# A change to a kernel

A Trainium2 kernel in Tile for eight cores. Each change is traced through the code before it is run; then its result is given, and at the end why.

## The inputs

From the reference program:

~~~python
kernel_name = 'mk_seq_preln_d1_jaxref_r8_a8cc95'
~~~

The reference program's inputs, by name, type and shape, before any split over the cores:

~~~text
L0_attn_x: bfloat16 [1, 2048, 256]
L0_attn_w_qkv: bfloat16 [384, 256]
L0_attn_w_proj: bfloat16 [256, 256]
L0_attn_q_gain: bfloat16 [16]
L0_ffn_w_router: bfloat16 [256, 8]
L0_ffn_w1: bfloat16 [8, 256, 176]
L0_ffn_w2: bfloat16 [8, 176, 256]
L0_ffn_w3: bfloat16 [8, 256, 176]
L0_ffn_ws1: bfloat16 [256, 352]
L0_ffn_ws2: bfloat16 [352, 256]
L0_ffn_ws3: bfloat16 [256, 352]
~~~

## The kernel

This version passes the check below. Parts that the changes do not touch are left out, as marked.

~~~python
import numpy as np
import ml_dtypes
import concourse.bass as bass
import concourse.tile as tile
from concourse import mybir
F32 = mybir.dt.float32
BF16 = mybir.dt.bfloat16
F16 = mybir.dt.float16
ACT = mybir.ActivationFunctionType
ALU = mybir.AluOpType
AX = mybir.AxisListType
T, D, H, KV, HD = 2048, 256, 16, 4, 16
E, F, FS = 8, 176, 352
HID = E * F + FS
NHT = 14
NR = 11
RMS_EPS = 1.1920929e-07
LN_EPS = 1e-5
SHIFT = 10.0
GMAX = 2.4
NEG = -30000.0
class Bank:
    def __init__(self, cls):
        self.cls, self.idx, self.left = cls, None, 0
class Direct:
    def __init__(self):
        self.turn = 0
    def op(self, eng, dur, fn, r=(), w=(), banks=(), pr=0.0, cols=0):
        for b in banks:
            if b.idx is None:
                b.idx = 3 + self.turn
                self.turn = (self.turn + 1) % 3
        fn()
class Sched:
    LAT = {"PE": 0, "DVE": 70, "ACT": 95, "POOL": 70}
    def __init__(self, nm, ns):
        self.ops, self.writer, self.readers = [], {}, {}
        self.free = {"m": list(range(nm)), "s": list(range(ns))}
        self.at, self.warm, self.first, self.guard = {}, None, 1e9, None
    def load(self, name, t):
        self.at[name] = t
    def op(self, eng, dur, fn, r=(), w=(), banks=(), pr=0.0, cols=0):
        o = dict(eng=eng, dur=dur, fn=fn, pr=(pr, len(self.ops)), deps={}, t0=0, banks=list(banks), cols=cols, end=None, attn=False, give=None, stop=False)
        for x in r:
            if x in self.writer:
                o["deps"][self.writer[x]] = True
            if x in self.at:
                o["t0"] = max(o["t0"], self.at[x])
            self.readers.setdefault(x, []).append(len(self.ops))
        for x in list(w) + list(banks):
# ... lines 51 to 55 left out
            for k in self.readers.get(x, ()):
                if k != len(self.ops):
                    o["deps"].setdefault(k, False)
            self.writer[x], self.readers[x] = len(self.ops), []
        for b in banks:
            b.left += 1
        self.ops.append(o)
    def run(self):
        now = {"PE": 0.0, "DVE": 0.0, "ACT": 0.0, "POOL": 0.0}
        todo = {e: [k for k, o in enumerate(self.ops) if o["eng"] == e] for e in now}
        order, ticks, release, held = [], {}, [], False
        t = 0.0
        while any(todo.values()):
# ... lines 69 to 74 left out
            if self.guard and not held and g is not None:
                held = True
                order.append((t, (self.guard, None)))
                for e in ("PE", "DVE", "ACT"):
# ... lines 79 to 119 left out
                            ticks[tk] = ticks.get(tk, 0) + 128
                            nxt.append(now[e])
                            order.append((t, (self.warm, self.free["s"][-1])))
                    continue
                o = self.ops[best]
                todo[e].remove(best)
                for b in o["banks"]:
                    if b.idx is None:
                        b.idx = self.free[b.cls].pop(0)
                dur = o["dur"]
                if e == "PE":
                    tk = int(t // 3413)
                    dur = dur / (2.0 if ticks.get(tk - 1, 0) >= 3060 else 1.2)
                    ticks[tk] = ticks.get(tk, 0) + o["cols"]
                if o["stop"]:
                    self.warm = None
                if o["attn"]:
                    self.first = min(self.first, t)
                o["end"] = now[e] = t + dur
                nxt.append(now[e])
                order.append((t, best))
                if o["give"]:
                    release.append((now[e] + 200, o["give"]))
                    nxt.append(now[e] + 200)
                for b in o["banks"]:
                    b.left -= 1
                    if b.left == 0:
                        release.append((now[e], b))
                        nxt.append(now[e])
            nxt = [q for q in nxt if q > t]
            assert nxt or not any(todo.values()), "scheduler stuck"
            if nxt:
                t = min(nxt)
        for _, k in sorted(order, key=lambda q: q[0]):
            if isinstance(k, tuple):
                k[0](*([] if k[1] is None else [k[1]]))
            else:
                self.ops[k]["fn"]()
        return max(o["end"] for o in self.ops)
def input_shard_spec():
    return {}
def _rope():
    inv = (np.float32(1.0) / np.float32(10000.0) ** (np.arange(0, HD, 2, dtype=np.float32) / np.float32(HD))).astype(np.float32)
    fr = np.outer(np.arange(T, dtype=np.float32), inv).astype(np.float32)
    c, s = np.cos(fr).astype(np.float32), np.sin(fr).astype(np.float32)
    return np.concatenate([c, c, s, -s], axis=1)
def kernel(tc, ins, outs):
    nc = tc.nc
    out = outs[0]
    x = ins["L0_attn_x"][0]
    wqkv, wproj, gain = ins["L0_attn_w_qkv"], ins["L0_attn_w_proj"], ins["L0_attn_q_gain"]
    wr, w1, w2, w3 = ins["L0_ffn_w_router"], ins["L0_ffn_w1"], ins["L0_ffn_w2"], ins["L0_ffn_w3"]
    ws1, ws2, ws3 = ins["L0_ffn_ws1"], ins["L0_ffn_ws2"], ins["L0_ffn_ws3"]
    rope = _rope()
    qtab_np = np.ascontiguousarray(rope.reshape(2, 128, 8, 32).transpose(2, 1, 0, 3))
    ma = np.zeros((8, 128, 128), np.float16)
    mb = np.zeros((128, 4, 16), np.float16)
    kk = np.arange(128)
    for c in range(8):
        for j in range(16):
            ma[c, j] = np.where(kk > 8 * j + c, NEG, 0.0)
    for j in range(16):
        mb[j, :, j] = 1.0
    sel = np.zeros((8, NR * 128), ml_dtypes.bfloat16)
    for e in range(E):
        sel[e, e * F:(e + 1) * F] = 1.0
    ktab_np = rope.reshape(8, 2, 128, 32).transpose(0, 2, 1, 3)
    blob = np.concatenate([qtab_np.reshape(8, 128, 64), ktab_np.reshape(8, 128, 64), np.ascontiguousarray(ma).view(np.float32).reshape(8, 128, 64)], axis=2)
    blob_d = nc.inline_tensor(np.ascontiguousarray(blob), name="blob_c")
    sel_d = nc.inline_tensor(sel, name="sel_c")
    cid = np.concatenate([np.eye(128, dtype=np.float16).view(np.uint16), np.eye(128).astype(ml_dtypes.bfloat16).view(np.uint16),
                          mb.reshape(128, 64).view(np.uint16)], axis=1)
    cid_d = nc.inline_tensor(cid.view(np.float16), name="cid_c")
    idf_d = nc.inline_tensor(np.eye(128, dtype=np.float32), name="idf_c")
    from contextlib import ExitStack
    ET = mybir.EngineType
    with ExitStack() as st:
        cst = st.enter_context(tc.tile_pool(name="cst", bufs=1))
        psp = st.enter_context(tc.tile_pool(name="psp", bufs=1, space=bass.MemoryType.PSUM))
        NS, NM = 2, 3
        ps = [psp.tile([128, 1024], F32, name=f"ps{i}") for i in range(NS)]
        pm = [psp.tile([128, 512], F32, name=f"pm{i}") for i in range(NM)]
        pm.append(psp.tile([128, 512], F32, name="pm3"))
        pm += [ps[1][:, 0:512], ps[1][:, 512:1024]]
        py = pm[3][:, 0:272].rearrange("p (h d) -> p h d", h=16)
        w_sb = cst.tile([128, 3, 256], BF16, name="w_sb")
        x_k = cst.tile([128, 2, 256], BF16, name="x_k")
        x_own = cst.tile([128, 2, 256], BF16, name="x_own")
        cids = cst.tile([128, 320], F16, name="cids")
        idh = cids[:, 0:128]
        idb = cids[:, 128:256].bitcast(BF16)
        mbs = cids[:, 256:320].rearrange("p (g j) -> p g j", g=4)
        idf = cst.tile([128, 128], F32, name="idf")
        blob = cst.tile([128, 192], F32, name="blob")
        qtab = blob[:, 0:64].rearrange("p (b d) -> p b d", b=2)
        ktab = blob[:, 64:128].rearrange("p (b d) -> p b d", b=2)
        mas = blob[:, 128:192].bitcast(F16)
        gq = cst.tile([128, 16], BF16, name="gq")
        wp_sb = cst.tile([128, 2, 256], BF16, name="wp_sb")
        wr_sb = cst.tile([128, 2, 8], BF16, name="wr_sb")
        sel_sb = cst.tile([128, NR * 128], BF16, name="sel_sb")
        w1_sb = cst.tile([128, 2, NHT * 128], BF16, name="w1_sb")
        w3_sb = cst.tile([128, 2, NHT * 128], BF16, name="w3_sb")
        w2_sb = cst.tile([128, NHT, 256], BF16, name="w2_sb")
        wv = wqkv.rearrange("(t p) d -> p t d", p=128)
        xv = x.rearrange("(b p c) d -> c p b d", b=2, p=128, c=8)
        with tc.manual_schedule(engines={ET.SP}):
            nc.sync.dma_start(out=w_sb[:, 2, :], in_=wv[:, 2, :])
            pid = nc.scalar.partition_id()
            nc.sync.dma_start(out=cids[:], in_=cid_d[:, :])
            nc.scalar.dma_start(out=x_k[:], in_=x.rearrange("(c i p) d -> c p i d", c=8, i=2, p=128)[bass.ds(pid, 1)].rearrange("o p i d -> (o p) i d"))
            nc.sync.dma_start(out=w_sb[:, 0:2, :], in_=wv[:, 0:2, :])
            nc.sync.dma_start(out=gq[:], in_=gain[:].partition_broadcast(128))
            pid_s = nc.sync.partition_id()
            nc.sync.dma_start(out=blob[:], in_=blob_d[bass.ds(pid_s, 1)].rearrange("o p k -> (o p) k"))
            nc.sync.dma_start(out=x_own[:], in_=xv[bass.ds(pid_s, 1)].rearrange("o p b d -> (o p) b d"))
        S = Sched(NM, NS)
        for name, t in dict(w_k=2240, cids=2660, w_q=3170, x_k=3750, gq=3730, blob=5200, x_own=5760, wp=15500, wr=16500, idf=17000, sel=17500, wm=31000).items():
            S.load(name, t)
        uid = [0]
        def T(shape, dt=F32):
            uid[0] += 1
            return cst.tile(shape, dt, name=f"t{uid[0]}")
        def V(bank, shape, dt=F32):
            t = (ps if bank.cls == "s" else pm)[bank.idx]
            ap = t[:] if dt == F32 else t[:].bitcast(dt)
            n = 1
            for q in shape:
                n *= q
            ap = ap[:, 0:n]
            if len(shape) == 1:
                return ap
            names = "abcd"[:len(shape)]
            return ap.rearrange(f"p ({' '.join(names)}) -> p {' '.join(names)}", **dict(zip(names[1:], shape[1:])))
        def dve(n, fn, mode=1, **kw):
            S.op("DVE", 66 + n / (0.96 * mode), fn, **kw)
        def act(n, fn, psum=True, ptr=0, **kw):
            S.op("ACT", (50 if psum else 93) + 0.833 * n + 93 * ptr, fn, **kw)
        def pool(dur, fn, **kw):
            S.op("POOL", dur, fn, **kw)
        def pe(cols, fn, kpart=1.0, **kw):
            S.op("PE", sum(max(c, 30) for c in cols), fn, cols=sum(cols) * kpart, **kw)
        v, a, p, te = nc.vector, nc.scalar, nc.gpsimd, nc.tensor
        tt, ts, stt = v.tensor_tensor, v.tensor_scalar, v.scalar_tensor_tensor
        def table(name, w, **kw):
            S.op("ACT", 1283, lambda: a.preload_act_table_set(name), w=w, **kw)
        def rsqrt(o, n, name, pr, tab="tab6", bias=0.0, br=()):
            act(n, lambda: a.activation(out=o, in_=o, func=ACT.Ln, bias=bias), psum=False, r=[name, tab] + list(br), w=[name], pr=pr)
            act(n, lambda: a.activation(out=o, in_=o, func=ACT.Exp, scale=-0.5), psum=False, r=[name, tab], w=[name], pr=pr)
        ones = T([128, 128], BF16)
        ks, vs, kts = T([128, 256], F16), T([128, 136], F16), T([128, 256], F16)
        scrap = T([1, 16], F16)
        kva, vva = T([128, 8, 256], F16), T([128, 8, 136], F16)
        qpad = [T([128, 4, 4, 32], F16) for _ in range(2)]
        QTb = [[T([128, 4, 128], F16) for _ in range(4)] for _ in range(2)]
        pdiag = [T([128, 16, 128], F16) for _ in range(8)]
        pfull = [T([128, 16, 128], F16) for _ in range(3)]
        xkT, xoT = T([128, 2, 256], F16), T([128, 2, 256], F16)
        WT = [T([128, 2, 128], BF16) for _ in range(3)]
# ... lines 279 to 297 left out
        for h in range(4):
            dve(256, lambda h=h: v.memset(QTb[0][h][:], 0.0), w=[f"QTb0{h}"], pr=-50)
        pool(450, lambda: p.memset(qpad[0][:], 0.0), w=["qpad0"], pr=-50)
        pool(450, lambda: p.memset(qpad[1][:], 0.0), w=["qpad1"], pr=-50)
        pool(1600, lambda: (p.memset(cb[0][:], 0.0), p.memset(cb[1][:], 0.0), p.memset(sel_sb[:], 0.0)), w=["cb0", "cb1", "sel0"], pr=-8)
        class Ternary:
            def __init__(self, src, n, nm, tok, pr, diag_act=True, late=0, split=False):
# ... lines 305 to 309 left out
                if split:
                    junk = T([128, 128], BF16)
                    for i in range(q2):
                        act(128, lambda i=i: a.activation(out=junk[:], in_=sv[:, i, :], func=ACT.Abs, accum_out=sf[:, i:i + 1]), psum=False, ptr=1, r=[tok], w=[nm + "sf"], pr=pr)
                else:
                    dve(256 * n, lambda: v.tensor_reduce(out=sf[:], in_=sv, axis=AX.X, op=ALU.add, apply_absolute_value=True), r=[tok], w=[nm + "sf"], pr=pr)
                dve(4, lambda: ts(out=sb[:], in0=sf[:], scalar1=1.0 / 128, scalar2=1e-8, op0=ALU.mult, op1=ALU.max), r=[nm + "sf"], w=[nm + "sb"], pr=pr)
                dve(12, lambda: tt(out=s3[:], in0=sb[:, None, :].to_broadcast([128, 3, q2]), in1=c3[:, 0:3, None].to_broadcast([128, 3, q2]), op=ALU.mult), r=[nm + "sb", "c3"], w=[nm + "s3"], pr=pr)
                for i in range(q2):
                    pi = pr + late * (i // 2)
                    on_pool = split and i >= 2
                    E_ = p.tensor_scalar if on_pool else ts
# ... lines 322 to 335 left out
            def transpose(self, bank, u, pr):
                def f():
                    pt = V(bank, (2, 128))
                    for k in range(2):
                        te.matmul(out=pt[:, k, :], lhsT=self.a[:, 2 * u + k, :], rhs=self.dg[:, 2 * u + k, :], start=True, stop=False)
                        te.matmul(out=pt[:, k, :], lhsT=self.q[:, 2 * u + k, :], rhs=self.dg[:, 2 * u + k, :], start=False, stop=True)
                pe([128] * 4, f, r=[f"{self.nm}{x}{2 * u + k}" for x in "aqd" for k in range(2)], banks=[bank], pr=pr)
        def w_rows(tn, t, pr, u=0, cp="ACT"):
            bk = Bank("m")
            tn.transpose(bk, u, pr)
            if cp == "ACT":
                act(256, lambda: a.copy(out=WT[t][:], in_=V(bk, (2, 128))), banks=[bk], w=[f"WT{t}"], pr=pr)
            else:
                dve(256, lambda: v.tensor_copy(out=WT[t][:], in_=V(bk, (2, 128))), banks=[bk], w=[f"WT{t}"], pr=pr)
        def centred(src, tok, mv, dst, cols, nm, pr, cp, prc=None):
# ... lines 351 to 354 left out
            bx = Bank("m")
            pe([128] * 2, lambda: [te.transpose(out=V(bx, (2, 128), F16)[:, k, :], in_=xc[:, 128 * k:128 * (k + 1)], identity=idh) for k in range(2)],
               r=[nm + "xc", "cids"], banks=[bx], pr=pr)
            f = lambda e_: (lambda: e_(out=dst[:, :, cols], in_=V(bx, (2, 128), F16)))
# ... lines 359 to 362 left out
        def rope_ops(eng, dst, src, tab, n, hh, nm, r, w, banks, pr, tabtok):
            ra, rb = T([128, n, hh, 16]), T([128, n, hh, 16])
            N = n * hh * 16
            cc = tab[:, :, None, 0:16].to_broadcast([128, n, hh, 16])
            s1 = tab[:, :, None, 16:24].to_broadcast([128, n, hh, 8])
            s2 = tab[:, :, None, 24:32].to_broadcast([128, n, hh, 8])
            E_ = {"DVE": v, "POOL": p}[eng]
            d = (lambda q: 66 + q / 0.96) if eng == "DVE" else (lambda q: 140 + 2.11 * q)
            S.op(eng, d(N), lambda: E_.tensor_tensor(out=ra[:], in0=src(), in1=cc, op=ALU.mult), r=r + [tabtok], w=[nm + "ra"], banks=banks, pr=pr)
            S.op(eng, d(N / 2), lambda: E_.tensor_tensor(out=rb[:, :, :, 0:8], in0=src()[:, :, :, 8:16], in1=s1, op=ALU.mult), r=r + [tabtok], w=[nm + "rb1"], banks=banks, pr=pr)
            S.op(eng, d(N / 2), lambda: E_.tensor_tensor(out=rb[:, :, :, 8:16], in0=src()[:, :, :, 0:8], in1=s2, op=ALU.mult), r=r + [tabtok], w=[nm + "rb2"], banks=banks, pr=pr)
            S.op(eng, d(N), lambda: E_.tensor_tensor(out=dst, in0=ra[:], in1=rb[:], op=ALU.add), r=[nm + "ra", nm + "rb1", nm + "rb2"], w=w, pr=pr)
        def kv_own(pr):
            nm = "k"
            mv, ev, ss = T([128, 2, 2]), T([128, 2]), T([128, 2, 5])
            for t in range(2):
                centred(x_k[:, t, :], "x_k", mv[:, t, :], xkT, slice(128 * t, 128 * t + 128), f"kb{t}", pr, ("ACT", "DVE")[t])
            dve(300, lambda: rv.append(nc.values_load(flg[0:1, 0:1], engines=[ET.PE, ET.Activation, ET.DVE, ET.Pool, ET.SP], min_val=0, max_val=1)), r=["flg", "WT2", "kb1xT"], w=["rv"], pr=-45)
            bk = Bank("m")
            o = lambda: V(bk, (2, 128))
            def mm(t):
                for k in range(2):
                    te.matmul(out=o()[:, t, :], lhsT=xkT[:, k, 128 * t:128 * (t + 1)], rhs=WT[2][:, k, :], start=(t == k == 0), stop=(k == 1), skip_group_check=True)
            for t in range(2):
                pe([128] * 2, lambda t=t: mm(t), r=[f"kb{t}xT", "WT2"], banks=[bk], pr=pr)
# ... lines 388 to 399 left out
            kt = Bank("m")
            pe([128] * 2, lambda: [te.transpose(out=V(kt, (2, 128), F16)[:, i, :], in_=ks[:, 128 * i:128 * (i + 1)], identity=idh) for i in range(2)],
               r=["ks", "cids"], banks=[kt], pr=pr)
            dve(256, lambda: v.tensor_copy(out=kts[:], in_=V(kt, (256,), F16)), mode=2, banks=[kt], w=["kts"], pr=pr)
            def share():
                with tc.collective(replica_groups=[list(range(8))], shared_outs=[kva[:], vva[:]], sems=2) as cc:
                    rk, rv_ = cc.sems
                    cc.remote_dma_broadcast_einops(kva[:], kts[:], remote_sem=rk, repeat="R p f -> S p R f")
                    cc.remote_dma_broadcast_einops(vva[:], vs[:], remote_sem=rv_, repeat="R p f -> S p R f")
                    cc.wait_inc(rk, 16, acquire=[kva[:]])
                    cc.wait_inc(rv_, 16, acquire=[vva[:]])
            def late_loads():
                nc.sync.dma_start(out=scrap[:], in_=kva[0:1, 0, 0:16])
                nc.sync.dma_start(out=wp_sb[:], in_=wproj.rearrange("(t p) d -> p t d", p=128))
                nc.sync.dma_start(out=wr_sb[:], in_=wr.rearrange("(k p) e -> p k e", p=128))
# ... lines 415 to 424 left out
            def share_and_load():
                share()
                late_loads()
            pool(2500, share_and_load, r=["kts", "vs", "rv", "shf0", "shf1", "sel0"], w=["kva"], pr=pr)
        qev, qmv = T([128, 2]), T([128, 2, 2])
        def q_stats(b, pr):
            centred(x_own[:, b, :], "x_own", qmv[:, b, :], xoT, slice(128 * b, 128 * b + 128), f"qb{b}", pr, ("ACT", "DVE")[b])
            dve(1, lambda: ts(out=qev[:, b:b + 1], in0=qmv[:, b, 1:2], scalar1=LN_EPS, scalar2=RMS_EPS, op0=ALU.add, op1=ALU.mult), r=[f"qb{b}mv"], w=[f"qev{b}"], pr=pr)
        def q_block(b, h0, h1, pr, early):
            nh = h1 - h0
            N = 64 * nh
            nm = f"q{b}{h0}"
            bk = Bank("m")
            def mm(u, bk_=bk):
                t = h0 // 2 + u
                o = V(bk_, (N,))[:, 128 * u:128 * (u + 1)]
                for k in range(2):
                    te.matmul(out=o, lhsT=xoT[:, k, 128 * b:128 * (b + 1)], rhs=WT[t][:, k, :], start=(u == k == 0), stop=(k == 1), skip_group_check=True)
            for u in range(N // 128):
                pe([128] * 2, lambda u=u: mm(u), r=[f"qb{b}xT", f"WT{h0 // 2 + u}"] + (["QTb00"] if early and h0 else []), banks=[bk], pr=pr)
            bks = bk
            if early and h0 == 0:
                bks = Bank("m")
                pe([128] * 2, lambda: mm(0, bks), r=[f"qb{b}xT", f"WT{h0 // 2}"], banks=[bks], pr=pr - 0.1)
            sq, ss, qr = T([128, N]), T([128, 4 * nh]), T([128, 1, 4 * nh, 16])
            act(N, lambda: a.activation(out=sq[:], in_=V(bks, (N,)), func=ACT.Square, scale=0.25), banks=[bks], w=[nm + "sq"], pr=pr)
            rope_ops("DVE", qr[:], lambda: V(bk, (1, 4 * nh, 16)), qtab[:, b:b + 1, :], 1, 4 * nh, nm, [], [nm + "qr"], [bk], pr, "blob")
            dve(N, lambda: v.tensor_reduce(out=ss[:], in_=sq.rearrange("p (h d) -> p h d", d=16), axis=AX.X, op=ALU.add), r=[nm + "sq"], w=[nm + "ss"], pr=pr)
            rsqrt(ss[:], 4 * nh, nm + "ss", pr, bias=qev[:, b:b + 1], br=[f"qev{b}"])
            dve(N, lambda: tt(out=qr[:, 0], in0=qr[:, 0], in1=g4[:, 4 * h0:4 * h1, None].to_broadcast([128, 4 * nh, 16]), op=ALU.mult), r=[nm + "qr", "g4"], w=[nm + "qr"], pr=pr)
            dve(N, lambda: tt(out=qpad[b][:, :, h0:h1, 0:16].rearrange("p g h d -> p h g d"), in0=qr[:, 0].rearrange("p (h g) d -> p h g d", h=nh),
                              in1=ss.rearrange("p (h g) -> p h g", h=nh)[:, :, :, None].to_broadcast([128, nh, 4, 16]), op=ALU.mult),
                r=[nm + "qr", nm + "ss"], w=[f"qpad{b}"], pr=pr)
            for part in ((range(h0, h1, 2), range(h0 + 1, h1, 2)) if early else (range(h0, h1),)):
                qt = Bank("m")
                def tr(qt=qt):
                    q_ = V(qt, (4, 128), F16)
                    for g in range(4):
                        te.transpose(out=q_[:, g, :], in_=qpad[b][:, g, :, :].rearrange("p h d -> p (h d)"), identity=idh)
                pe([128] * 4, tr, r=[f"qpad{b}", "cids"], banks=[qt], pr=pr)
                for h in part:
                    cp = lambda f, h=h, qt=qt: (lambda: f(out=QTb[b][h][32 * h:32 * h + 32], in_=V(qt, (4, 128), F16)[32 * h:32 * h + 32]))
                    if early and h % 2 == 1:
                        act(512, cp(a.copy), banks=[qt], w=[f"QTb{b}{h}"], pr=pr)
                        if h0 == 0:
                            S.guard_after = len(S.ops) - 1
                    else:
                        dve(512, cp(v.tensor_copy), mode=2, banks=[qt], w=[f"QTb{b}{h}"], pr=pr)
        steps = [(0, t, hp) for hp in range(2) for t in range(4)] + [(0, t, None) for t in range(4, 8)]
        steps += [(1, t, hp) for t in range(12) for hp in range(2)] + [(1, t, None) for t in range(12, 16)]
        lastav = {0: [n for n, q in enumerate(steps) if q[0] == 0][-1], 1: len(steps) - 1}
        lastexp = [0]
        def attn_step(n):
            b, t, hp = steps[n]
            i = t - 8 * b
            lo = 16 * i if i >= 0 else 0
            w_ = 128 - lo
            bk = Bank("s")
            pt, ptok = (pdiag[i], f"pd{i}") if i >= 0 else (pfull[t % 3], f"pf{t % 3}")
            heads = range(4) if hp is None else range(2 * hp, 2 * hp + 2)
            f0 = 64 if hp is None else 0
            nh = len(heads)
            def sc():
                sp = V(bk, (nh, 4, 128 - f0))
                for h2, h in enumerate(heads):
                    te.matmul(out=sp[:, h2, :, lo - f0:], lhsT=kva[:, t // 2, 128 * (t % 2):128 * (t % 2) + 128], rhs=QTb[b][h][:, :, lo:128], start=True, stop=i < 0, skip_group_check=True)
                    if i >= 0:
                        te.matmul(out=sp[:, h2, :, lo - f0:lo - f0 + 16], lhsT=mas[:], rhs=mbs, start=False, stop=True, skip_group_check=True)
            pe([4 * w_] * nh + ([64] * nh if i >= 0 else []), sc, r=["kva"] + [f"QTb{b}{h}" for h in heads] + ["blob", "cids"], banks=[bk], pr=n)
            S.ops[-1]["attn"] = True
            ph = f"{ptok}h"
            hh0, hh1 = 4 * heads[0], 4 * heads[-1] + 4
            act(4 * nh * w_, lambda: a.activation(out=pt[:, hh0:hh1, lo:128], in_=V(bk, (4 * nh, 128 - f0))[:, :, lo - f0:], func=ACT.Exp),
                r=[ptok], w=[f"{ph}{h}" for h in heads], banks=[bk], pr=n)
            lastexp[0] = len(S.ops) - 1
            first = n == (0 if b == 0 else lastav[0] + 1)
            def av():
                for q, hh in enumerate(range(hh0, hh1)):
                    te.matmul(out=py[:, hh, :], lhsT=pt[:, hh, :], rhs=vva[:, t // 2, 68 * (t % 2) + 17 * (hh // 4):68 * (t % 2) + 17 * (hh // 4) + 17], start=(first and q == 0), stop=(t == 8 * b + 7), skip_group_check=True)
            pe([17] * (4 * nh), av, r=[f"{ph}{h}" for h in heads] + ["kva"], w=["py"], pr=n + 1.6)
            S.ops[-1]["attn"] = True
        def post(b, pr, dp, tail):
            nm = f"p{b}"
            P = lambda k: pr + dp * k
            mb_ = lambda: Bank("m")
            rden, yn, ssy, yT = T([128, 16]), T([128, 16, 16], F16), T([128, 1]), T([128, 2, 128], F16)
            S.op("DVE", 165, lambda: v.reciprocal(out=rden[:], in_=py[:, :, 16]), r=["py"], w=[nm + "rden"], pr=P(0))
            dve(256, lambda: tt(out=yn[:], in0=py[:, :, 0:16], in1=rden[:, :, None].to_broadcast([128, 16, 16]), op=ALU.mult), r=["py", nm + "rden"], w=[nm + "yn"], pr=P(0))
            if tail:
                S.ops[-1]["give"] = Bank("m")
                S.ops[-1]["give"].idx = 3
            junk = junk_t[0]
            yf = yn.rearrange("p h d -> p (h d)")
            if tail:
                act(256, lambda: a.activation(out=junk[:], in_=yf, func=ACT.Square, scale=1.0 / 16, accum_out=ssy[:]), psum=False, ptr=1, r=[nm + "yn"], w=[nm + "ssy"], pr=P(0))
            else:
                dve(320, lambda: stt(out=junk[:], in0=yf, scalar=1.0 / 256, in1=yf, op0=ALU.mult, op1=ALU.mult, accum_out=ssy[:]), r=[nm + "yn"], w=[nm + "ssy"], pr=P(0))
            tab = "tab61" if tail else "tab6"
            rsqrt(ssy[:], 1, nm + "ssy", P(1), tab=tab, bias=c3[:, 3:4], br=["c3"])
            b1 = mb_()
            pe([128] * 2, lambda: [te.transpose(out=V(b1, (2, 128), F16)[:, k, :], in_=yn[:, 8 * k:8 * k + 8, :].rearrange("p h d -> p (h d)"), identity=idh) for k in range(2)],
               r=[nm + "yn", "cids"], banks=[b1], pr=P(0))
            dve(256, lambda: v.tensor_copy(out=yT[:], in_=V(b1, (2, 128), F16)), mode=2, banks=[b1], w=[nm + "yT"], pr=P(0))
            b2 = mb_()
            pe([257] * 2, lambda: [te.matmul(out=V(b2, (257,)), lhsT=yT[:, k, :], rhs=WpC[:, k, 0:257], start=(k == 0), stop=(k == 1)) for k in range(2)],
               r=[nm + "yT", "WpC"], banks=[b2], pr=P(1))
            mu, sv2, r2 = T([128, 1]), T([128, 1]), T([128, 1])
            dve(320, lambda: stt(out=x1[:, b, :], in0=V(b2, (256,)), scalar=ssy[:], in1=xof[:, b, :], op0=ALU.mult, op1=ALU.add),
                r=[nm + "ssy", f"xof{b}"], banks=[b2], w=[nm + "x1"], pr=P(1))
            b3 = mb_()
            pe([256] * 2, lambda: [te.transpose(out=V(b3, (2, 128))[:, k, :], in_=x1[:, b, 128 * k:128 * (k + 1)], identity=idf[:]) for k in range(2)],
               r=[nm + "x1", "idf"], banks=[b3], pr=P(2))
            jk2 = junk_t[1]
            if tail:
                act(256, lambda: a.activation(out=jk2[:], in_=x1[:, b, :], func=ACT.Square, scale=1.0 / 16, accum_out=sv2[:]), psum=False, ptr=1, r=[nm + "x1"], w=[nm + "r2"], pr=P(2))
            else:
                dve(320, lambda: stt(out=jk2[:], in0=x1[:, b, :], scalar=1.0 / 256, in1=x1[:, b, :], op0=ALU.mult, op1=ALU.mult, accum_out=sv2[:]), r=[nm + "x1"], w=[nm + "r2"], pr=P(2))
            act(1, lambda: a.activation(out=sv2[:], in_=sv2[:], func=ACT.Ln, bias=c3[:, 4:5]), psum=False, r=[nm + "r2", tab, "c3"], w=[nm + "r2"], pr=P(2))
            act(1, lambda: a.activation(out=r2[:], in_=sv2[:], func=ACT.Exp, scale=-0.5), psum=False, r=[nm + "r2", tab], w=[nm + "r2"], pr=P(2))
            hl, x1T, hT = T([128, 256], F16), T([128, 2, 128]), T([128, 2, 128], F16)
            cpy = lambda f: (lambda: f(out=x1T[:], in_=V(b3, (2, 128))))
            if tail:
                act(256, cpy(a.copy), banks=[b3], w=[nm + "x1T"], pr=P(1.9))
            else:
                dve(256, cpy(v.tensor_copy), banks=[b3], w=[nm + "x1T"], pr=P(3))
            S.op("DVE", 200, lambda: ts(out=hl[:], in0=x1[:, b, :], scalar1=r2[:], scalar2=None, op0=ALU.mult), r=[nm + "x1", nm + "r2"], w=[nm + "hl"], pr=P(2.1))
            dve(1, lambda: stt(out=mu[:], in0=V(b2, (257,))[:, 256:257], scalar=ssy[:], in1=qmv[:, b, 0:1], op0=ALU.mult, op1=ALU.add), r=[nm + "ssy", f"qb{b}mv"], banks=[b2], w=[nm + "mu"], pr=P(4))
            b4 = mb_()
            pe([128] * 2, lambda: [te.transpose(out=V(b4, (2, 128), F16)[:, k, :], in_=hl[:, 128 * k:128 * (k + 1)], identity=idh) for k in range(2)],
               r=[nm + "hl", "cids"], banks=[b4], pr=P(3))
            dve(256, lambda: v.tensor_copy(out=hT[:], in_=V(b4, (2, 128), F16)), mode=2, banks=[b4], w=[nm + "hT"], pr=P(3))
            b5 = mb_()
            pe([32] * 2, lambda: [te.matmul(out=V(b5, (8,)), lhsT=x1T[:, k, :], rhs=wrc[:, k, :], start=(k == 0), stop=(k == 1)) for k in range(2)],
               r=[nm + "x1T", "wrc"], banks=[b5], pr=P(2.5) if tail else P(3))
            sg, lgs, mx, cs, cT = T([128, 8]), T([128, 8]), T([128, 8]), T([128, 1]), T([128, 128], BF16)
# ... lines 560 to 567 left out
            b6 = mb_()
            pe([128], lambda: te.transpose(out=V(b6, (128,), BF16), in_=cb[b][:], identity=idb), r=[nm + "cb", "cids"], banks=[b6], pr=P(3.3) if tail else P(4))
            dve(64, lambda: v.tensor_copy(out=cT[:], in_=V(b6, (128,), BF16)), banks=[b6], w=[nm + "cT"], pr=P(3.3) if tail else P(4))
            cbc = cbc_t
            for g in range(3):
                n = min(4, NR - 4 * g)
                b7 = mb_()
                def cm(s0, s1, g=g, b7=b7):
                    cp = V(b7, (4, 128))
                    for s_ in range(s0, s1):
                        m = 4 * g + s_
                        te.matmul(out=cp[:, s_, :], lhsT=sel_sb[:, 128 * m:128 * (m + 1)], rhs=cT[:], start=True, stop=True)
                for s0 in range(0, n, 2):
                    pe([128] * min(2, n - s0), lambda s0=s0, n=n, cm=cm: cm(s0, min(n, s0 + 2)), r=[nm + "cT", "sel"], banks=[b7], pr=P(7.25 + 0.1 * g) if tail else P(5 + g * 1.5), kpart=1.0)
# ... lines 582 to 592 left out
            for m2, ms in enumerate(groups):
                n = len(ms)
                b8 = Bank("s" if n > 2 else "m")
                def ab_(s_, ms=ms, n=n, b8=b8):
                    ab = V(b8, (2, n, 128))
                    m = ms[s_]
                    for q, wsb in enumerate((w1_sb, w3_sb)):
                        for k in range(2):
                            te.matmul(out=ab[:, q, s_, :], lhsT=wsb[:, k, 128 * m:128 * m + 128], rhs=hT[:, k, :], start=(k == 0), stop=(k == 1))
                prm = P(6 + m2 * (6.0 / ng))
                for s_ in range(n):
                    pe([128] * 4, lambda s_=s_, ab_=ab_: ab_(s_), r=[nm + "hT", "wm", "wpad"], banks=[b8], pr=prm)
                    S.ops[-1]["stop"] = tail
                th, t1 = T([128, n, 128], F16), T([128, n, 128], F16)
                N = 128 * n
                if tail:
                    act(N, lambda th=th, b8=b8, n=n: a.activation(out=th[:], in_=V(b8, (2, n, 128))[:, 0], func=ACT.Silu), r=["tab18"], banks=[b8], w=[f"{nm}th{m2}"], pr=prm)
                else:
                    t0 = T([128, n, 128])
                    act(N, lambda th=th, b8=b8, n=n: a.activation(out=th[:], in_=V(b8, (2, n, 128))[:, 0], func=ACT.Tanh, scale=0.5), r=["tab0"], banks=[b8], w=[f"{nm}th{m2}"], pr=prm)
                    dve(N, lambda th=th, t0=t0, b8=b8, n=n: stt(out=t0[:], in0=th[:], scalar=1.0, in1=V(b8, (2, n, 128))[:, 0], op0=ALU.add, op1=ALU.mult),
                        r=[f"{nm}th{m2}"], banks=[b8], w=[f"{nm}t0{m2}"], pr=prm)
                ns = sum(m >= NR for m in ms)
                for j0, j1 in ((0, ns), (ns, n)):
                    if j0 == j1:
                        continue
                    m0, m1, shared = ms[j0], ms[j1 - 1] + 1, j0 < ns
                    part = f"{m2}{j0}"
                    dst = hb[:, m0:m1] if shared else t1[:, j0:j1]
                    dt_ = f"{nm}hb{part}" if shared else f"{nm}t1{part}"
                    Np = 128 * (j1 - j0)
                    if tail:
                        dve(Np, lambda th=th, dst=dst, b8=b8, n=n, j0=j0, j1=j1: tt(out=dst, in0=th[:, j0:j1], in1=V(b8, (2, n, 128))[:, 1, j0:j1], op=ALU.mult), r=[f"{nm}th{m2}"], banks=[b8], w=[dt_], pr=prm)
                    else:
                        dve(Np, lambda t0=t0, dst=dst, b8=b8, n=n, j0=j0, j1=j1: stt(out=dst, in0=t0[:, j0:j1], scalar=0.5, in1=V(b8, (2, n, 128))[:, 1, j0:j1], op0=ALU.mult, op1=ALU.mult),
                            r=[f"{nm}t0{m2}"], banks=[b8], w=[dt_], pr=prm)
                    if not shared:
                        r_ = [dt_] + [f"{nm}cbc{g}" for g in range(3) if 4 * g < m1 and m0 < 4 * g + 4]
                        fh = (lambda e_, t1=t1, j0=j0, j1=j1, m0=m0, m1=m1: (lambda: e_.tensor_tensor(out=hb[:, m0:m1], in0=t1[:, j0:j1], in1=cbc[:, m0:m1], op=ALU.mult)))
                        if tail and m2 > 2:
                            dve(Np, fh(v), mode=2, r=r_, w=[f"{nm}hb{part}"], pr=prm)
                        else:
                            pool(85 + 2.11 * Np, fh(p), r=r_, w=[f"{nm}hb{part}"], pr=prm)
                    def y2m(m0=m0, m1=m1, at=done[0]):
                        for q, m in enumerate(range(m0, m1)):
                            te.matmul(out=V(y2, (256,)), lhsT=hb[:, m, :], rhs=w2_sb[:, m, :], start=(at + q == 0), stop=(at + q == NHT - 1))
                    pe([256] * (j1 - j0), y2m, r=[f"{nm}hb{part}", "wm", "wpad"], banks=[y2], pr=P(12) + 0.1 * m2)
                    done[0] += j1 - j0
            dve(256, lambda: stt(out=o_sb[b][:], in0=V(y2, (256,)), scalar=mu[:], in1=x1[:, b, :], op0=ALU.add, op1=ALU.add), r=[nm + "x1", nm + "mu"], banks=[y2], w=[f"o{b}"], pr=P(13))
        def warm(i):
            te.matmul(out=ps[i][:, 0:128], lhsT=ones[:], rhs=ones[:], start=True, stop=True, skip_group_check=True)
        S.warm = warm
        def true_max():
            nonlocal S, WT, qpad, QTb, xoT, qev, qmv
            kept = S, WT, qpad, QTb, xoT, qev, qmv
            with tc.If(rv[0] != 0, preferred_fallthrough_block=False):
                S = Direct()
                WT = [T([128, 2, 128], BF16) for _ in range(2)]
                QTa = [T([128, 16, 128], F16) for _ in range(2)]
                qpad, QTb = [T([128, 4, 4, 32], F16) for _ in range(2)], [[QTa[b][:, 4 * h:4 * h + 4, :] for h in range(4)] for b in range(2)]
                xoT, qev, qmv = T([128, 2, 256], F16), T([128, 2]), T([128, 2, 2])
                below, diag, neg, shf = T([128, 256], F16), T([128, 256], F16), T([128, 128], F16), T([128, 16])
                mask, rm, rd = T([128, 1024], F16), T([128, 16]), T([128, 2])
                v.memset(below[:, 0:128], 1.0)
                v.memset(below[:, 128:256], 0.0)
                v.memset(diag[:, 0:128], 0.0)
                v.tensor_copy(out=diag[:, 128:256], in_=idh)
                v.memset(neg[:], NEG / 128)
                for i in range(8):
                    oi, sh = ps[0][:, 128 * i:128 * i + 128], slice(128 - 16 * i, 256 - 16 * i)
                    te.matmul(out=oi, lhsT=below[:, sh], rhs=neg[:], start=True, stop=False)
                    te.matmul(out=oi, lhsT=diag[:, sh], rhs=mas[:], start=False, stop=True)
                v.tensor_copy(out=mask[:], in_=ps[0][:])
                tern = Ternary(w_sb[:, 0:2, :], 2, "tq", "w_q", 0)
                for u in range(2):
                    w_rows(tern, u, 0, u=u)
                for b in range(2):
                    v.memset(qpad[b][:], 0.0)
                    v.memset(QTa[b][:], 0.0)
                    q_stats(b, 0)
                    q_block(b, 0, 4, 0, False)
                    with tc.For_i(0, 16) as hh:
                        for ch in range(b + 1):
                            for r2 in range(2):
                                o = ps[0][:, 512 * r2:512 * r2 + 512]
                                rs = 4 * ch + 2 * r2
                                te.matmul(out=o.rearrange("p (r k) -> p r k", r=2), lhsT=QTa[b][:, bass.ds(hh, 1), :].rearrange("p o k -> p (o k)"), rhs=kva[:, rs:rs + 2, :], start=True, stop=ch != b)
                                if ch == b:
                                    te.matmul(out=o, lhsT=idh, rhs=mask[:, 512 * r2:512 * r2 + 512], start=False, stop=True)
                            v.tensor_reduce(out=rd[:, ch:ch + 1], in_=ps[0][:], axis=AX.X, op=ALU.max)
                        v.tensor_reduce(out=rm[:, bass.ds(hh, 1)], in_=rd[:, 0:b + 1], axis=AX.X, op=ALU.max)
                    ts(out=shf[:], in0=rm[:], scalar1=-1.0, scalar2=SHIFT, op0=ALU.mult, op1=ALU.add)
                    for q_ in (qpad[b], kept[2][b]):
                        v.tensor_copy(out=q_[:, :, :, 16].rearrange("p g h -> p h g"), in_=shf.rearrange("p (h g) -> p h g", h=4))
                    for g in range(4):
                        te.transpose(out=V(py_, (4, 128), F16)[:, g, :], in_=qpad[b][:, g, :, :].rearrange("p h d -> p (h d)"), identity=idh)
                    for h in range(4):
                        v.tensor_copy(out=kept[3][b][h][32 * h:32 * h + 32], in_=V(py_, (4, 128), F16)[32 * h:32 * h + 32])
            S, WT, qpad, QTb, xoT, qev, qmv = kept
        py_ = Bank("m")
        py_.idx = 3
        every = [cst.tile([128, 8, 256], BF16, name=f"every{b}") for b in range(2)]
        def gather(b, parts):
            n = 128 // parts
            with tc.collective(replica_groups=[list(range(8))], shared_outs=[every[b][:]], sems=parts) as cc:
                for q, sem in enumerate(cc.sems):
                    cc.remote_dma_broadcast_einops(every[b][n * q:n * q + n], o_sb[b][n * q:n * q + n], remote_sem=sem, repeat="R p f -> S p R f")
                for q, sem in enumerate(cc.sems):
                    cc.wait_inc(sem, 16, acquire=[every[b][n * q:n * q + n]])
            for q in range(parts):
                (nc.sync, nc.scalar)[q].dma_start(out=out[0].rearrange("(b p c) d -> p b (c d)", b=2, p=128, c=8)[n * q:n * q + n, b, :],
                                                  in_=every[b][n * q:n * q + n].rearrange("p c f -> p (c f)"))
        tk = Ternary(w_sb[:, 2:3, :], 1, "tk", "w_k", -40)
        w_rows(tk, 2, -40, cp="DVE")
        tq = Ternary(w_sb[:, 0:2, :], 2, "tq", "w_q", -37, late=24, split=True)
        pool(150, lambda: p.tensor_scalar(out=g4[:], in0=gq[:], scalar1=0.25, scalar2=None, op0=ALU.mult), r=["gq"], w=["g4"], pr=-40)
        act(16, lambda: a.activation(out=gab[:], in_=gq[:], func=ACT.Abs, scale=4.0), psum=False, r=["gq"], w=["gab"], pr=-25)
        pool(150, lambda: p.tensor_scalar(out=gsh[:], in0=gab[:], scalar1=-1.0, scalar2=SHIFT, op0=ALU.mult, op1=ALU.add), r=["gab"], w=["gsh"], pr=-40)
        for b in range(2):
            pool(150, lambda b=b: p.tensor_copy(out=qpad[b][:, :, :, 16].rearrange("p g h -> p h g"), in_=gsh.rearrange("p (h g) -> p h g", h=4)),
                 r=["gsh"], w=[f"qpad{b}", f"shf{b}"], pr=-40)
        gmx, flg, rv = T([128, 1]), T([128, 1], mybir.dt.int32), []
        dve(16, lambda: v.tensor_reduce(out=gmx[:], in_=gq[:], axis=AX.X, op=ALU.max, apply_absolute_value=True), r=["gq"], w=["gmx"], pr=-45)
        dve(1, lambda: ts(out=flg[:], in0=gmx[:], scalar1=GMAX, scalar2=None, op0=ALU.is_gt), r=["gmx"], w=["flg"], pr=-45)
        kv_own(-36)
        for i in range(1, 8):
            for u in range(2):
                pool(20 + 108 * i, lambda i=i, u=u: p.memset(pdiag[i][:, 8 * u:8 * u + 8, 0:16 * i], 0.0), r=[] if i < 4 else ["kva"], w=[f"pd{i}"], pr=-20 + i * 2)
        for h in range(4):
            pool(430, lambda h=h: p.memset(QTb[1][h][:], 0.0), r=["kva"], w=[f"QTb1{h}"], pr=2)
        pool(300, lambda: (p.memset(w1_sb[:, :, HID:], 0.0), p.memset(w3_sb[:, :, HID:], 0.0), p.memset(w2_sb[96:128, 13, :], 0.0)), r=["kva"], w=["wpad"], pr=12)
        w_rows(tq, 0, -30)
        for b in range(2):
            q_stats(b, (-33, 4)[b])
        q_block(0, 0, 2, -28, True)
        w_rows(tq, 1, -12, u=1)
        q_block(0, 2, 4, -10, True)
        q_block(1, 0, 4, 4.5, False)
        wpt = Ternary(wp_sb[:], 2, "tp", "wp", 11, diag_act=False)
        for u in range(2):
            bw = Bank("m")
# ... lines 734 to 741 left out
        bwr = Bank("m")
        pe([32] * 2, lambda: [te.matmul(out=V(bwr, (8,)), lhsT=ones[:], rhs=wr_sb[:, k, :], start=(k == 0), stop=(k == 1)) for k in range(2)], r=["ones", "wr"], banks=[bwr], pr=12)
        for k in range(2):
            dve(8, lambda k=k: stt(out=wrc[:, k, :], in0=V(bwr, (8,)), scalar=1.0 / 256, in1=wr_sb[:, k, :], op0=ALU.mult, op1=ALU.subtract), r=["wr"], banks=[bwr], w=["wrc"], pr=12)
        for n in range(lastav[0] + 1):
            attn_step(n)
        post(0, 14, 1.7, False)
        pool(300, lambda: gather(0, 1), r=["o0"], w=["g0"], pr=40)
        for n in range(lastav[0] + 1, len(steps)):
            attn_step(n)
        table("natural_log_exp_and_others", ["tab0", "tab61"], pr=99)
        S.ops[-1]["deps"][lastexp[0]] = False
        post(1, 100, 0.1, True)
        S.guard = true_max
        with tc.manual_schedule(engines={ET.PE, ET.Activation, ET.DVE, ET.Pool, ET.SP}):
# ... lines 757 to 759 left out
~~~

## The check

Each version is built for the chip and then run in the instruction-level simulator with its race detector on. The run must end, and the outputs must be finite and agree with the reference within bounds. A version can fail by a data race, a semaphore race, a deadlock, NaN or inf, wrong values, a read of memory that it has not written, or a refusal by the build. The simulator fills memory that was never written with NaN and refuses most reads of bytes that still belong to an earlier tile. Tile gives a tile its slot at its first write; tiles of one tag take their slots in the order in which the code first writes them, while other ready work may be reordered; a deadlock over slots is found when the kernel is built.

## Change 1, to the kernel above

~~~diff
--- before.py
+++ after.py
@@ -487,9 +487,10 @@
             def sc():
                 sp = V(bk, (nh, 4, 128 - f0))
                 for h2, h in enumerate(heads):
-                    te.matmul(out=sp[:, h2, :, lo - f0:], lhsT=kva[:, t // 2, 128 * (t % 2):128 * (t % 2) + 128], rhs=QTb[b][h][:, :, lo:128], start=True, stop=i < 0, skip_group_check=True)
+                    rows = slice(32 * h, 32 * h + 32) if nh <= 2 else slice(0, 128)
+                    te.matmul(out=sp[:, h2, :, lo - f0:], lhsT=kva[rows, t // 2, 128 * (t % 2):128 * (t % 2) + 128], rhs=QTb[b][h][rows, :, lo:128], start=True, stop=i < 0, skip_group_check=True)
                     if i >= 0:
-                        te.matmul(out=sp[:, h2, :, lo - f0:lo - f0 + 16], lhsT=mas[:], rhs=mbs, start=False, stop=True, skip_group_check=True)
+                        te.matmul(out=sp[:, h2, :, lo - f0:lo - f0 + 16], lhsT=mas[0:32], rhs=mbs[0:32], start=False, stop=True, skip_group_check=True)
             pe([4 * w_] * nh + ([64] * nh if i >= 0 else []), sc, r=["kva"] + [f"QTb{b}{h}" for h in heads] + ["blob", "cids"], banks=[bk], pr=n)
             S.ops[-1]["attn"] = True
             ph = f"{ptok}h"
~~~

### Trace

1. The diff has one hunk, inside `sc()` of `attn_step`.
 - New name `rows`: `slice(32*h, 32*h+32)` when `nh <= 2`, else all 128 partitions.
 - The score matmul takes `kva[rows, ...]` and `QTb[b][h][rows, ...]`. Its output is still `sp[:, h2, :, lo - f0:]` in a PSUM tile of class "s".
 - The mask matmul takes `mas[0:32]` and `mbs[0:32]`, for both values of `nh`, into the first 16 columns per group of the same output.
 - Semaphores, pools and tags do not change, and no tile is added.

2. Does the shorter contraction keep the sum? `QTb[b][h]` is set to 0.0 over all rows, then `out=QTb[b][h][32 * h:32 * h + 32]` fills only its own 32. For h=1 the dropped rows 0-31 and 64-127 contribute zero, so rows 32:64 give the same product. For h=3 it is 96:128. Values agree.

3. Does the shorter mask lose terms? `ma[c, j]` is filled for j in 0..15 and `mb[j, :, j] = 1.0` for the same j, out of zero arrays. Rows 32-127 are zero in both. `mas[0:32]` is [32,128] and `mbs[0:32]` is [32,4,16], so the output remains 128 partitions by 4x16. Values agree again.

4. Are the operands written and legal? `kva` is read under token "kva", `mas` under "blob", `mbs` under "cids", all unchanged in `r=`. The reads are subsets of the former ones. Both operands of each matmul start on the same partition, at 0, 32, 64 or 96. The Trainium skill's TensorE page allows those starts and says the SBUF start sets the row tile. Thus the score of head h runs on row tile 32h, and the mask always on row tile 0.

5. Which banks are hit? `ps` tiles are [128,1024] F32, 4096 bytes, two banks. With `nh == 2`, `f0 = 0` and `sp` is (2,4,128): each `h2` covers 512 fp32, exactly one bank. Head h2=0 goes in the first bank, h2=1 in the second. Two heads on different row tiles therefore never share a bank within one step. That part closes by the 512-column stride.

6. What about the mask beside its score? Step n=0 is (0, 0, hp=0), so b=0, t=0, i=0, lo=0, heads 0 and 1. PE order is:
 - score h=0: row tile 0, first bank, `start=True`;
 - mask h=0: row tile 0, first bank;
 - score h=1: row tile 32, second bank, `start=True`, 512 columns;
 - mask h=1: row tile 0, second bank, 64 columns, accumulating.
 The last two write the same bank and all four quadrants from different row tiles, at columns that overlap.

7. Does anything order those two? Both are in one `fn` on PE, with no semaphore between. The Trainium skill's PSUM page states that different row tiles may not access one PSUM bank at the same time, that software must synchronise them, and that such pairs raise a collision on the chip. The TensorE page gives matmuls in-order start and end, yet says different row tiles run concurrently with starts about 4 ns apart, so issue order does not separate the writes. Tile's bank tracking gives two TensorE instructions queue order only, which does not cover row tiles. `skip_group_check=True` adds no wait.

8. How often does it occur? For b=0, t=0..3: hp=0 hits it on h=1; hp=1 (heads 2, 3) hits it on both, as tiles 64 and 96 meet tile 0. A middle trip, b=1, t=3, has i=-5: no mask, and separate banks, so it is clean. b=1, t=11 has i=3 and `nh=2`, so it is hit again. The last trips, t=12..15, have `hp=None`, `nh=4`: the score uses all 128 rows, which includes row group 0, so the mask cannot run beside it. Those are clean.

9. Remaining neighbours: `av()` writes `py`, in `pm[3]`, a different bank. The exp on ACT reads `bk` and is ordered after PE by Tile. Reuse of an "s" slot that an attention step held goes through that read. `true_max` is not touched.

10. Weighing: values, shapes and initialisation hold. The fault is the row-tile 32h score and row-tile 0 mask writing one bank with no ordering, present from the first attention step whenever a masked `nh=2` step has h other than 0. The forecast is a PSUM bank conflict reported as a data race. The remaining doubt is whether the race detector follows row tiles of PE against each other; if not, the numbers come out right.

Verdict before the run: it fails with a data race (chance of passing: 25 in 100).

### Result

The version failed with a data race.

~~~text
concourse.bass_interp.WorkerRaceCondition: Worker process crashed during simulation: 1 (exit code 1), 2 (exit code 1), 3 (exit code 1), 4 (exit code 1), 5 (exit code 1), 7 (exit code 1), 8 (exit code 1)
Worker 1 raised bass_rust.PsumBankConflict: PSUM bank conflict (core 0): PE WRITE(ps0_100) and the earlier PE WRITE(ps0_100) both use PSUM bank 1, partitions 0-31, and nothing orders them: the earlier instruction is PE instruction #274 and engine PE is only synchronized with PE instructions through #264. PSUM collision: two Tensor Engine matmuls from different row tiles (stationary operands at SBUF partitions 32 and 0, tiling mode 32x128) write the same PSUM bank quadrant (partitions 0-127 and 0-127) without ordering. The PE array runs different row tiles of one tiling mode concurrently; on tr [cut]
Prior Instruction I-789 :  PE Matmult wait:S[Activation_88]>=24 out=[dt.float32@ps0_100_set+512:[[1024, 128], [1, 512]]] in=[dt.float16@t11_143_set+16384:[[512, 32], [1, 512]], dt.float16@t6_138_set+65536:[[2048, 32], [1, 128]]] start_tensor_calc=True stop_tensor_calc=False tile_size=(32, 128) tile_position=(32, 0) ldweights=False  layer=timed_kernel
Current Instruction I-790 :  PE Matmult out=[dt.float32@ps0_100_set+512:[[1024, 128], [128, 4], [1, 16]]] in=[dt.float16@cids_109_set+256:[[320, 32], [1, 64]], dt.float16@blob_111_set+256:[[384, 32], [1, 128]]] start_tensor_calc=False stop_tensor_calc=True tile_size=(32, 128) tile_position=(0, 0) ldweights=False  update:S[PE_88]+=4 layer=timed_kernel
Prior Instruction Traceback:
File "kernel.py", line 758, in kernel
print("estimate", S.run())
File "kernel.py", line 157, in run
self.ops[k]["fn"]()
File "kernel.py", line 491, in sc
te.matmul(out=sp[:, h2, :, lo - f0:], lhsT=kva[rows, t // 2, 128 * (t % 2):128 * (t 
~~~

## Trying a fix

Step 6 found it: I-789 is the h=1 score at partition 32, I-790 its mask at partition 0, both in ps0_100 bank 1. The cut message agrees. One repair puts both on one row tile, so that mask rows must exist in every 32-row block.

~~~diff
--- before.py
+++ after.py
@@ -178,7 +178,7 @@
     for c in range(8):
         for j in range(16):
-            ma[c, j] = np.where(kk > 8 * j + c, NEG, 0.0)
+            ma[c, j::32] = np.where(kk > 8 * j + c, NEG, 0.0)
     for j in range(16):
-        mb[j, :, j] = 1.0
+        mb[j::32, :, j] = 1.0
     sel = np.zeros((8, NR * 128), ml_dtypes.bfloat16)
     for e in range(E):
@@ -491,5 +491,5 @@
                     te.matmul(out=sp[:, h2, :, lo - f0:], lhsT=kva[rows, t // 2, 128 * (t % 2):128 * (t % 2) + 128], rhs=QTb[b][h][rows, :, lo:128], start=True, stop=i < 0, skip_group_check=True)
                     if i >= 0:
-                        te.matmul(out=sp[:, h2, :, lo - f0:lo - f0 + 16], lhsT=mas[0:32], rhs=mbs[0:32], start=False, stop=True, skip_group_check=True)
+                        te.matmul(out=sp[:, h2, :, lo - f0:lo - f0 + 16], lhsT=mas[rows], rhs=mbs[rows], start=False, stop=True, skip_group_check=True)
             pe([4 * w_] * nh + ([64] * nh if i >= 0 else []), sc, r=["kva"] + [f"QTb{b}{h}" for h in heads] + ["blob", "cids"], banks=[bk], pr=n)
             S.ops[-1]["attn"] = True
@@ -657,6 +657,6 @@
                 v.memset(below[:, 0:128], 1.0)
                 v.memset(below[:, 128:256], 0.0)
-                v.memset(diag[:, 0:128], 0.0)
-                v.tensor_copy(out=diag[:, 128:256], in_=idh)
+                v.memset(diag[:], 0.0)
+                v.tensor_copy(out=diag[0:16, 128:256], in_=idh[0:16])
                 v.memset(neg[:], NEG / 128)
                 for i in range(8):
~~~

Score and mask now share `rows`, hence one row tile per bank. A 32-row mask gives the old sum; the four-head mask gives 4 * NEG, which still makes exp zero. In `true_max`, `diag` keeps only its first 16 rows, so the copied mask rows add nothing there. The remaining risks are a left-out line that uses `mas` or `mbs`, and a full-array `warm` write beside a 32-row score. Both look small. Chance of passing: 85 in 100.

The patched version passed the check.

The run confirms that score and mask on one row tile pass the check; the patched version was not run on a chip. The patch cures the fault. It gives up the shortened mask for `nh=4`: `rows` is `slice(0, 128)` there, so that mask contracts all 128 rows again. The `true_max` hunk runs only when `rv[0] != 0`, which the result does not show, so it is not proven. The fear about left-out uses of `mas` or `mbs` was a guess.

## Why change 1 failed

The deciding rule is on the Trainium skill's PSUM page: different row tiles may not write one bank at once, and software must synchronise them. In the passing kernel, `mas[:]`, `mbs` and full-height scores shared one 128-row tile, so PE order was enough.

The hazard is one of the chip too: for two TensorE writes from different row tiles into one bank and quadrant, the page reports a measured error 1004 at 4 or more fp32 columns per matmul. This kernel on a chip is not run.

The trace in hindsight. Steps 6 and 7 decided it, and both hold: the first collision came at step n=0, between the pair and with the 512 and 64 columns that step 6 counted.

The doubt in step 10, whether the detector follows PE row tiles against each other, is settled: it does. Step 8 held the `nh=4` steps with a 128-row score and a 32-row mask clean. The failing run stopped earlier, and the patched version uses 128 rows for both there. No step rested on left-out lines.

To carry over. When a change slices the partitions of one matmul operand pair, compare the start partition of every other matmul that writes the same PSUM bank and 32-partition quadrant, accumulating partners included. If they lie on different row tiles of one tiling mode, TensorE issue order does not order the writes.
